# A change to a kernel

A Trainium2 kernel in raw Bass. Each change is traced through the code before it is run; then its result is given, and at the end why.

## The inputs

The reference program's inputs, by name, type and shape:

~~~text
x: float32 [8, 30, 30, 512]
L0_conv_w_q: float32 [512, 512]
L0_conv_b_q: float32 [512]
L0_conv_w_k: float32 [512, 512]
L0_conv_b_k: float32 [512]
L0_conv_w_v: float32 [512, 512]
L0_conv_b_v: float32 [512]
L0_conv_w_o: float32 [512, 512]
L0_conv_b_o: float32 [512]
L0_conv_dist_bias: float32 [60, 8]
L0_conv_dir_bias: float32 [16, 8]
L0_conv_ln1_g: float32 [512]
L0_conv_ln1_b: float32 [512]
L0_conv_w1: float32 [512, 2048]
L0_conv_b1: float32 [2048]
L0_conv_w2: float32 [2048, 512]
L0_conv_b2: float32 [512]
L0_conv_ln2_g: float32 [512]
L0_conv_ln2_b: float32 [512]
~~~

## The kernel

This version passes the check below. Parts that the changes do not touch are left out, as marked.

~~~python
from contextlib import ExitStack
import concourse.bass as bass
from concourse import mybir
F32 = mybir.dt.float32
F32R = mybir.dt.float32r
I32 = mybir.dt.int32
ALU = mybir.AluOpType
ACT = mybir.ActivationFunctionType
P = 128
IMAGES, GRID, D = 8, 30, 512
S = GRID * GRID
NH = 8
DK = D // NH
FF = 2048
KC = D // P
PAIRS = NH // 2
FC = FF // P
LN_EPS = 1e-5
DISTS, DIRS = 60, 16
ROWS = 4
TILE = ROWS * GRID
TILES = -(-GRID // ROWS)
LAST = S - (TILES - 1) * TILE
SPAD = TILES * TILE
HALF = S // 2
SHIFTS = GRID + ROWS * (TILES - 1) + 2
UROWS, UCOLS = SHIFTS + ROWS - 1, 2 * GRID - 1
WINDOW = SHIFTS * GRID
SCALE = DK ** -0.5
def tile_rows(t):
    return TILE if t < TILES - 1 else LAST
def prepare(nc, dram, x_hi, x_lo, wv, v, k_hi1, q_hi2, ident, spread):
    with ExitStack() as ctx:
        def sb(name, shape, dt=F32):
            return ctx.enter_context(nc.sbuf_tensor(name, shape, dt))
        def sem(name):
            return ctx.enter_context(nc.semaphore(name))
        CH = 413
        NCH = UROWS * UCOLS // CH
# ... lines 40 to 44 left out
        u_ps = ctx.enter_context(nc.psum_tensor("u_ps", [P, 4, 512], F32))
# ... lines 46 to 57 left out
        with nc.Block() as block:
            @block.sync
            def _(sp):
                sp.dma_start(table[0:DISTS, :], dram["dist_bias"]).then_inc(table_landed, 16)
                sp.dma_start(table[DISTS:DISTS + DIRS, :], dram["dir_bias"]).then_inc(table_landed, 16)
                sp.dma_start(onehot[:, :], dram["displacement_onehot"]).then_inc(table_landed, 16)
                for i, name in enumerate(("w_q", "w_k")):
                    for k in range(KC):
                        sp.dma_start(qk_split[:, :, i, 1, k].bitcast(F32),
                                     dram[name][k * P:(k + 1) * P, :].rearrange("p (c n) -> p c n", c=PAIRS))\
                          .then_inc(raw_landed[i], 16)
                with sp.Fori(0, KC) as k:
                    sp.dma_start(wv[:, 1, bass.ds(k, 1)].rearrange("p a n -> p (a n)").bitcast(F32),
                                 dram["w_v"][bass.ds(k * P, P), :]).then_inc(raw_landed[2], 16)
                with sp.Fori(0, KC) as k:
                    sp.dma_start(x_lo[:, bass.ds(k, 1)].rearrange("p a n -> p (a n)").bitcast(F32),
                                 dram["x_t"][bass.ds(k * P, P), 0:S]).then_inc(first_x_landed, 16)
                sp.wait_ge(u_copied, NCH)
                for w in range(GRID):
                    sp.dma_start(dram["skew"][:, w].rearrange("h (r c) -> h r c", c=GRID),
                                 u_view[:, :, GRID - 1 - w:2 * GRID - 1 - w]).then_inc(skew_stored, 16)
                sp.wait_ge(skew_stored, 16 * GRID)
            @block.scalar
            def _(act):
                for i in range(2):
                    act.wait_ge(raw_landed[i], 16 * KC)
                    for c in range(PAIRS):
                        nc.scalar.activation(qk_split[:, c, i, 0], qk_split[:, c, i, 1].bitcast(F32),
                                             ACT.Copy).then_inc(w_hi_done, 1)
                act.wait_ge(raw_landed[2], 16 * KC)
                nc.scalar.activation(wv[:, 0], wv[:, 1].bitcast(F32), ACT.Copy).then_inc(w_hi_done, 1)
                act.wait_ge(first_x_landed, 16 * KC)
                for k in range(KC):
                    nc.scalar.activation(x_hi[:, k], x_lo[:, k].bitcast(F32), ACT.Copy).then_inc(x_hi_done, 1)
                act.wait_ge(w_lo_done, 2 * PAIRS)
                act.dma_start(dram["qk_weights"].rearrange("c p n -> p c n"),
                              qk_split[:, :, :, :, :, :].rearrange("p c i s k n -> p c (i s k n)").bitcast(F32)).then_inc(split_stored, 16)
                act.wait_ge(split_stored, 16)
            @block.vector
            def _(dve):
                for j in range(NCH):
                    dve.wait_ge(u_ready, j + 1)
                    nc.vector.tensor_copy(u_sb[:, j * CH:(j + 1) * CH], u_ps[0:NH, j % 4, 0:CH]).then_inc(u_copied, 1)
                n = 0
                for i in range(2):
                    for c in range(PAIRS):
                        n += 1
                        dve.wait_ge(w_hi_done, n)
                        nc.vector.tensor_tensor(qk_split[:, c, i, 1], qk_split[:, c, i, 1].bitcast(F32),
                                                qk_split[:, c, i, 0].bitcast(F32), ALU.subtract).then_inc(w_lo_done, 1)
                dve.wait_ge(w_hi_done, n + 1)
                nc.vector.tensor_tensor(wv[:, 1], wv[:, 1].bitcast(F32), wv[:, 0].bitcast(F32),
                                        ALU.subtract).then_inc(w_lo_done, 1)
                for k in range(KC):
                    dve.wait_ge(x_hi_done, k + 1)
                    nc.vector.tensor_tensor(x_lo[:, k], x_lo[:, k].bitcast(F32), x_hi[:, k].bitcast(F32), ALU.subtract)
            @block.gpsimd
            def _(pool):
                nc.gpsimd.memset(ident[:, :], 0.0).then_inc(constant_step, 1)
                nc.gpsimd.memset(spread[:, :, :], -1.0).then_inc(constant_step, 1)
                pool.wait_ge(constant_step, 2)
                nc.gpsimd.affine_select(out=ident[:, :], in_=ident[:, :], compare_op=ALU.not_equal, fill=1.0,
                                        base=0, pattern=[[-1, TILE]], channel_multiplier=1).then_inc(constant_step, 1)
                flat = spread[:, :, :].rearrange("p a n -> p (a n)")
                nc.gpsimd.affine_select(out=flat, in_=flat, compare_op=ALU.is_ge, fill=0.0, base=0,
                                        pattern=[[1, SPAD]], channel_multiplier=-TILE).then_inc(constant_step, 1)
                pool.wait_ge(constant_step, 4)
                nc.gpsimd.affine_select(out=flat, in_=flat, compare_op=ALU.is_ge, fill=0.0, base=TILE - 1,
                                        pattern=[[-1, SPAD]], channel_multiplier=TILE)
                for t in range(TILES):
                    nc.gpsimd.memset(v[:, t, :, DK:DK + 1], 1.0)
                nc.gpsimd.memset(q_hi2[:, :, S:SPAD].bitcast(F32), 0.0).then_inc(constant_step, 1)
                pool.wait_ge(constant_step, 5)
                nc.gpsimd.memset(k_hi1[DK:DK + TILES, :, :].bitcast(F32), 1.0)
            @block.tensor
            def _(pe):
                pe.wait_ge(table_landed, 48)
                for j in range(NCH):
                    if j >= 4:
                        pe.wait_ge(u_copied, j - 3)
                    nc.tensor.matmul(u_ps[0:NH, j % 4, 0:CH], table[:, :], onehot[:, j * CH:(j + 1) * CH],
                                     start=True, stop=True).then_inc(u_ready, 1)
def attention(nc, dram, images, x_hi, x_lo, wv, v, k_hi1, q_hi2, ident, spread):
    with ExitStack() as ctx:
        def sb(name, shape, dt=F32):
            return ctx.enter_context(nc.sbuf_tensor(name, shape, dt))
        def ps(name):
            return ctx.enter_context(nc.psum_tensor(name, [P, 2, 512], F32))
        def sem(name):
            return ctx.enter_context(nc.semaphore(name))
        STEPS = NH * TILES
        RING = 4
# ... lines 150 to 190 left out
        N = None
        FIRST = [[(N, N, N), (N, 0, N), (1, N, N), (2, N, 3), (4, N, N), (5, N, 6), (7, N, N), (N, N, N)],
                 [(N, N, N), (N, N, N), (N, 0, N), (1, N, N), (2, N, 3), (4, N, 5), (6, N, 7), (N, N, N)]]
        FIRST_V = [[], [], [0, 1], [2, 3], [4, 5], [6, 7], [], []]
        TURN_V = 6
        WEIGHED = [[0, 1, 1, 1, 1, 1, 1, 2], [1, 0, 1, 1, 1, 1, 1, 2]]
        def halves(a):
            return a.rearrange("p (t n) -> p t n", t=2)
        def window(h, rows, top):
            stop = top - S
            return halves(bias[0:rows, h, top:(stop if stop >= 0 else None):-1])
        def projected(h):
            return h // 2 + 1 if h % 2 == 0 and h // 2 + 1 < PAIRS else None
        def each_image(eng, image):
            with eng.Fori(0, images - 1) as b:
                image(b, True)
            image(images - 1, False)
# ... lines 208 to 211 left out
            def _(sp):
                for counted in from_one:
                    sp.sem_inc(counted, 1)
        with nc.Block() as block:
            @block.sync
            def _(sp):
                def load_pair(c):
                    sp.dma_start(w_qk[:, :, :, :, :].rearrange("p i s k n -> p (i s k n)").bitcast(F32),
                                 dram["qk_weights"][c]).then_inc(wqk_landed, 16)
                sp.dma_start(b_qk[:, 0], dram["b_q"]).then_inc(small_landed, 16)
                sp.dma_start(b_qk[:, 1], dram["b_k"]).then_inc(small_landed, 16)
                sp.dma_start(bv[:, :], dram["b_v"].to_broadcast([TILE, D])).then_inc(small_landed, 16)
                load_pair(0)
                for a in range(ROWS):
                    o = (ROWS - 1 - a) * GRID
                    sp.dma_start(bias[a * GRID:(a + 1) * GRID, :, :],
                                 dram["skew"][:, :, o:o + WINDOW].rearrange("h w n -> w h n")).then_inc(bias_landed, 16)
                def image(b, has_next):
                    for c in range(1, PAIRS):
                        sp.wait_ge(qk_ready, b * (2 * PAIRS) + (2 * c + 1))
                        load_pair(c)
                    if has_next:
                        sp.wait_ge(v_ready, b * TILES + (TILES + 1))
                        sp.wait_ge(qk_ready, b * (2 * PAIRS) + (2 * PAIRS + 1))
                        load_pair(0)
                        with sp.Fori(0, KC) as k:
                            sp.dma_start(x_lo[:, bass.ds(k, 1)].rearrange("p a n -> p (a n)").bitcast(F32),
                                         dram["x_t"][bass.ds(k * P, P), bass.ds(b * S + S, S)]).then_inc(x_landed, 16)
                each_image(sp, image)
            @block.gpsimd
            def _(pool):
                def lower_qk(b, h):
                    s, j, r = h % 2, h // 2 % 2, DK * (h % 2)
                    pool.wait_ge(hi_copied, b * NH + (h + 1))
                    nc.gpsimd.tensor_tensor(q_lom[0:DK, s, 0:S], q_f[r:r + DK, j], q_hi2[r:r + DK, s, 0:S].bitcast(F32),
                                            ALU.subtract).then_inc(q_lo_done, 1)
                    pool.wait_ge(q_lo_done, b * NH + (h + 1))
                    nc.gpsimd.tensor_tensor(k_hilo[DK:P, s], k_f[r:r + DK, j], k_hilo[r:r + DK, s].bitcast(F32),
                                            ALU.subtract).then_inc(lo_split, 1)
                    pool.wait_ge(lo_split, b * NH + (h + 2))
                def lower_x(b, k):
                    pool.wait_ge(x_upper_done, b * KC + (k + 1))
                    nc.gpsimd.tensor_tensor(x_lo[:, k], x_lo[:, k].bitcast(F32), x_hi[:, k].bitcast(F32),
                                            ALU.subtract).then_inc(x_split, 1)
                    pool.wait_ge(x_split, b * KC + (k + 2))
                def image(b, has_next):
                    lower_qk(b, 0)
                    for h in range(1, NH):
                        lower_qk(b, h)
                    if has_next:
                        for k in range(KC):
                            lower_x(b, k)
                each_image(pool, image)
            @block.scalar
            def _(act):
                def stage(b, i, c):
                    act.wait_ge(qk_ready, b * (2 * PAIRS) + (2 * c + i + 2))
                    act.wait_ge(lo_split, b * NH + max(2 * c - 1, 1))
                    src = st[0] if c == 0 and i == 1 else s1
                    out = halves(q_f[:, c % 2, S - 1::-1]) if i == 0 else halves(k_f[:, c % 2])
                    nc.scalar.activation(out, src[:, :, 0:HALF], ACT.Identity, bias=b_qk[:, i, c:c + 1],
                                         scale=SCALE if i == 0 else 1.0).then_inc(qk_staged, 1)
                def upper(b, h, part):
                    s, j, r = h % 2, h // 2 % 2, DK * (h % 2)
                    if part == 0:
                        act.wait_ge(qk_staged, b * (2 * PAIRS) + (2 * (h // 2) + 2))
                        act.wait_ge(scores_ready, b * STEPS + (1 + (TILES * (h - 1) if h else 0)))
                        nc.scalar.activation(q_hi2[0:DK, s, 0:S], q_f[r:r + DK, j], ACT.Copy)
                        nc.scalar.activation(k_hilo[0:DK, s], k_f[r:r + DK, j], ACT.Copy).then_inc(head_hi, 1)
                    else:
                        nc.scalar.activation(q_hi2[DK:P, s, 0:S], q_f[r:r + DK, j], ACT.Copy)
                        if r:
                            nc.scalar.activation(k_hilo[DK:P, s], k_f[r:r + DK, j], ACT.Copy)
                        nc.scalar.activation(k_hi1[0:DK, s], k_f[r:r + DK, j], ACT.Copy).then_inc(hi_copied, 1)
                def upper_x(b, k):
                    act.wait_ge(x_landed, b * (KC * 16) + KC * 16)
                    nc.scalar.activation(x_hi[:, k], x_lo[:, k].bitcast(F32), ACT.Copy).then_inc(x_upper_done, 1)
                def exponentials(b, h, t):
                    s = TILES * h + t
                    act.wait_ge(biased, b * STEPS + (s + 2))
                    a = probs[0:tile_rows(t), s % RING]
                    nc.scalar.activation(a, a, ACT.Exp).then_inc(exped, 1)
                def take_context(b, h):
                    act.wait_ge(pv_done, b * STEPS + (TILES * (h + 1) + 1))
                    act.wait_ge(ctx_stored, b * (NH * 32) + (h * 32 + 1))
                    nc.scalar.activation(halves(ctx_sb[:, S - 1::-1]), ct[0:DK + 1, :, 0:HALF], ACT.Copy).then_inc(ctx_copied, 1)
                def store_context(b, h):
                    act.wait_ge(ctx_copied, b * NH + (h + 2))
                    act.dma_start(dram["ctx"][h * DK:(h + 1) * DK, bass.ds(b * S, S)], ctx_sb[0:DK, :]).then_inc(ctx_stored, 16)
                    act.dma_start(dram["sums"][h:h + 1, bass.ds(b * S, S)], ctx_sb[DK:DK + 1, :]).then_inc(ctx_stored, 16)
# ... lines 302 to 304 left out
                def image(b, has_next):
# ... lines 306 to 309 left out
                    for h in range(NH):
                        if h + 1 < NH:
                            upper(b, h + 1, 0)
                        for t in range(TILES):
                            exponentials(b, h, t)
                            if t < 2 and projected(h):
                                stage(b, t, projected(h))
                            if h and t == (0 if projected(h) else 1):
                                take_context(b, h - 1)
                            if t == 2 and h:
                                store_context(b, h - 1)
                            if t == 2 and h + 1 < NH:
                                upper(b, h + 1, 1)
                            if has_next and h == NH - 2 and 3 <= t < 3 + KC:
                                upper_x(b, t - 3)
                    take_context(b, NH - 1)
                    store_context(b, NH - 1)
                each_image(act, image)
                act.wait_ge(ctx_stored, images * NH * 32 + 1)
            @block.vector
            def _(dve):
                def take_v(b, t):
                    dve.wait_ge(v_ready, b * TILES + (t + 2))
                    m = tile_rows(t)
                    nc.vector.tensor_tensor(v[0:m, t, :, 0:DK], st[(t // 2 + 1) % 2][0:m, t % 2, :].rearrange("p (h n) -> p h n", n=DK),
                                            bv[0:m, :].rearrange("p (h n) -> p h n", n=DK), ALU.add).then_inc(v_staged, 1)
                def first_max(b, h, t):
                    top = (SHIFTS - ROWS + 1 - ROWS * t) * GRID + GRID - 1
                    for n in range(2):
                        dve.wait_ge(first_ready, b * (2 * STEPS) + (2 * (TILES * h + t) + n + 1))
                        dve.sem_inc(first_seen, 1)
                        nc.vector.tensor_tensor_reduce(s1[0:TILE, n, 0:HALF], s1[0:TILE, n, 0:HALF], window(h, TILE, top)[:, n],
                                                       1.0, -3e38, ALU.add, ALU.max, half_maxima[:, n, t:t + 1]).then_inc(maxed, 1)
                def join_max(b, h):
                    dve.wait_ge(maxed, b * (2 * STEPS) + 2 * TILES * (h + 1))
                    nc.vector.tensor_tensor(maxima[:, :], half_maxima[:, 0], half_maxima[:, 1], ALU.max).then_inc(max_joined, 1)
                def spread_max(b, h):
                    dve.wait_ge(turned, b * NH + (h + 1))
                    a = s1[0:TILES, 0:1, 0:TILE].to_broadcast([TILES, TILES, TILE])
                    nc.vector.tensor_tensor(q_lom[DK:DK + TILES, h % 2, :].rearrange("p (a n) -> p a n", a=TILES),
                                            a, spread[:, :, :], ALU.mult).then_inc(max_spread, 1)
                def add_bias(b, h, t):
                    s, m = TILES * h + t, tile_rows(t)
                    dve.wait_ge(scores_ready, b * STEPS + (s + 2))
                    if s >= RING:
                        dve.wait_ge(pv_done, b * STEPS + (s - RING + 2))
                    top = ROWS * (TILES - 1 - t) * GRID + S - 1
                    nc.vector.tensor_tensor(halves(probs[0:m, s % RING, :]), st[s % 2][0:m, :, 0:HALF], window(h, m, top),
                                            ALU.add).then_inc(biased, 1)
                dve.wait_ge(small_landed, 48)
                dve.wait_ge(bias_landed, 16 * ROWS)
                def image(b, has_next):
                    dve.wait_ge(pv_done, b * STEPS + 1)
                    for t in range(TILES):
                        for i in FIRST_V[t]:
                            first_max(b, 0, i)
                        if t == TURN_V:
                            spread_max(b, 0)
                        take_v(b, t)
                        if t == TURN_V - 1:
                            join_max(b, 0)
                    for h in range(NH):
                        for t in range(TILES):
                            before, after, between = FIRST[projected(h) is not None][t] if h + 1 < NH else (N, N, N)
                            if t == TILES - 1 and h + 1 < NH:
                                spread_max(b, h + 1)
                            if before is not N:
                                first_max(b, h + 1, before)
                            add_bias(b, h, t)
                            for i in (after, between):
                                if i is not N:
                                    first_max(b, h + 1, i)
                            if t == TILES - 2 and h + 1 < NH:
                                join_max(b, h + 1)
                each_image(dve, image)
            @block.tensor
            def _(pe):
                def project(b, i, c):
# ... lines 388 to 398 left out
                    for k in range(KC):
                        for w, xs in ((0, x_hi), (0, x_lo), (1, x_hi)):
                            for n in range(2):
                                mm = nc.tensor.matmul(out[:, n, 0:HALF], w_qk[:, i, w, k, :],
                                                      xs[:, k, n * HALF:(n + 1) * HALF],
                                                      start=(k == 0 and w == 0 and xs is x_hi),
                                                      stop=(k == KC - 1 and w == 1))
                    mm.then_inc(qk_ready, 1)
                def project_v(b, t, between):
# ... lines 408 to 414 left out
                    for k in range(KC):
                        for xs, w in ((x_hi, 0), (x_hi, 1), (x_lo, 0)):
                            mm = nc.tensor.matmul(st[(t // 2 + 1) % 2][0:m, t % 2, :], xs[:, k, t * TILE:t * TILE + m], wv[:, w, k],
                                                  start=(k == 0 and xs is x_hi and w == 0),
                                                  stop=(k == KC - 1 and xs is x_lo))
                        if k == KC // 2 - 1 and between:
                            first_scores(b, 0, between[0])
                    mm.then_inc(v_ready, 1)
# ... lines 423 to 437 left out
                def turn_max(b, h):
                    pe.wait_ge(max_joined, b * NH + (h + 1))
                    nc.tensor.matmul(s1[0:TILES, 0, 0:TILE], maxima[:, :], ident[:, :], start=True, stop=True)\
                      .then_inc(turned, 1)
# ... lines 442 to 459 left out
                def weigh_values(b, h, t, h_next=None, between=None):
                    m, i = tile_rows(t), TILES * h + t
                    pe.wait_ge(exped, b * STEPS + (i + 1))
                    if t == 0:
                        pe.wait_ge(ctx_copied, b * NH + (h + 1))
                    for n in range(2):
                        mm = nc.tensor.matmul(ct[0:DK + 1, n, 0:HALF], v[0:m, t, h], probs[0:m, i % RING, n * HALF:(n + 1) * HALF],
                                              start=(t == 0), stop=(t == TILES - 1))
                        if n == 0 and between is not N:
                            first_scores(b, h_next, between)
                    mm.then_inc(pv_done, 1)
                def image(b, has_next):
# ... lines 472 to 477 left out
                    for h in range(NH):
                        for t in range(TILES):
                            before, after, between = FIRST[projected(h) is not None][t] if h + 1 < NH else (N, N, N)
                            if t == TILES - 1 and h + 1 < NH:
                                turn_max(b, h + 1)
                            if before is not N:
                                first_scores(b, h + 1, before)
                            scores(b, h, t)
                            late.append((h, t))
                            if t == 0 and projected(h):
                                project(b, 0, projected(h))
                            if after is not N:
                                first_scores(b, h + 1, after)
                            for u in range(WEIGHED[projected(h) is not None][t] if late[1:] else 0):
                                weigh_values(b, *late.pop(0), h + 1, between if not u else N)
                            if t == 1 and projected(h):
                                project(b, 1, projected(h))
                    if has_next:
# ... lines 496 to 500 left out
TOKENS = IMAGES * S
SUB = 120
SUBS = 3
TT = SUB * SUBS
NT = TOKENS // TT
NEWTON = 3
RSQRT_MAGIC = 0x5F3759DF
def feed_forward(nc, dram):
    with ExitStack() as ctx:
        def sb(name, shape, dt=F32):
            return ctx.enter_context(nc.sbuf_tensor(name, shape, dt))
        def ps(name, shape):
            return ctx.enter_context(nc.psum_tensor(name, shape, F32))
        def sem(name):
            return ctx.enter_context(nc.semaphore(name))
        wo = [sb(f"wo_{p}", [P, KC, D], F32R) for p in ("hi", "lo")]
        w1 = [sb(f"w1_{p}", [P, KC, FF], F32R) for p in ("hi", "lo")]
        w2 = [sb(f"w2_{p}", [P, FC, D], F32R) for p in ("hi", "lo")]
        bo_row, g1_row, be1_row, g2_row, be2_row = (sb(n, [SUB, D]) for n in ("bo_row", "g1_row", "be1_row", "g2_row", "be2_row"))
        b1_col = sb("b1_col", [P, FC])
        g1_col = sb("g1_col", [P, KC])
# ... lines 522 to 525 left out
        z_ps = ps("z_ps", [P, SUBS, 512])
        weights = [("w_o", wo, 0, KC), ("w1", w1, 0, KC // 2), ("w1", w1, KC // 2, KC)]
        weights += [("w2", w2, f, f + KC) for f in range(0, FC, KC)]
        weights_landed = [sem(f"weights_landed{n}") for n in range(len(weights))]
        weights_hi = sem("weights_hi")
        weights_lo = sem("weights_lo")
# ... lines 532 to 540 left out
        c_inv = sb("c_inv", [P, 2, TT])
        res = sb("res", [SUB, 2, SUBS, D])
        parts_t = [[sb(f"parts_{p}_{e}", [P, KC, TT], F32R) for p in ("hi", "lo")] for e in range(2)]
        g = sb("g", [P, 2, TT])
# ... lines 545 to 555 left out
        x_landed = [sem("x_landed_even"), sem("x_landed_odd")]
        x_biased = sem("x_biased")
        z_ready = sem("z_ready")
        z_taken = sem("z_taken")
        ln_step = sem("ln_step")
        ln_passed = sem("ln_passed")
        normed1 = sem("normed1")
        normed2 = sem("normed2")
        turned = sem("turned2")
        turn_staged = sem("turn_staged")
        a_hi = sem("a_hi")
        a_split = sem("a_split")
        h_ready = sem("h_ready")
        g_done = sem("g_done")
        h_hi = sem("h_hi")
        h_split = sem("h_split")
        y_step = sem("y_step")
        y_taken = sem("y_taken")
        scaled = sem("scaled")
        residual_ready = sem("residual_ready")
        out_ready = sem("out_ready")
        out_stored = [sem("out_stored_even"), sem("out_stored_odd")]
        LN_OPS = SUBS * 2 + 3 + 3 * NEWTON
        CONTEXT_AT, OUT_AT, NORM_AT, TURN_AT = 2, 6, 8, 13
        TURNED = [[]] * TURN_AT + [[0, 1, 2], [3]] + [[]] * (FC - TURN_AT - 2)
        TAKEN = [[]] * TURN_AT + [[0, 1], [2, 3]] + [[]] * (FC - TURN_AT - 2)
        def tiles(eng, front, body, tail):
            front(0, 0, 0)
            body(0, 0, 0, False, True)
            with eng.Fori(0, (NT - 2) // 2) as u:
                body(u * 2 + 1, u, 1, True, True)
                body(u * 2 + 2, u + 1, 0, True, True)
            body(NT - 1, (NT - 1) // 2, 1, True, False)
            tail(NT - 1, 1)
        def nothing(*_):
            return None
        with nc.Block() as block:
            @block.sync
            def _(sp):
                def load_context(t, c):
                    if c == 0:
                        sp.wait_ge(a_split, t * KC)
                    sp.wait_ge(ctx_split, t * KC + (c - 1 if c >= 2 else 0))
                    sp.sem_inc(sp_passed, 1)
                    sp.dma_start(c_raw[:, c % 2], dram["ctx"][c * P:(c + 1) * P, bass.ds(t * TT, TT)])\
                      .then_inc(ctx_landed[c % 2], 16)
                    for i in range(2):
                        sp.dma_start(c_inv[i * DK:(i + 1) * DK, c % 2],
                                     dram["inverse"][2 * c + i:2 * c + i + 1, bass.ds(t * TT, TT)].to_broadcast([DK, TT]))\
                          .then_inc(ctx_landed[c % 2], 16)
                def load_x(t, u, e):
                    sp.wait_ge(out_stored[e], u * 16)
                    sp.dma_start(res[:, e], dram["x"][bass.ds(t * TT, TT), :].rearrange("(s p) n -> p s n", p=SUB))\
                      .then_inc(x_landed[e], 16)
                def load_weights(n):
                    name, to, begin, end = weights[n]
                    with sp.Fori(begin, end) as k:
                        sp.dma_start(to[1][:, bass.ds(k, 1)].rearrange("p a n -> p (a n)").bitcast(F32),
                                     dram[name][bass.ds(k * P, P), :]).then_inc(weights_landed[n], 16)
                def front(t, u, e):
                    sp.dma_start(sums[:, :], dram["sums"].rearrange("h (a n) -> (h a) n", a=P // NH)).then_inc(sums_landed, 16)
                    load_weights(0)
                    for row, name in ((bo_row, "b_o"), (g1_row, "ln1_g"), (be1_row, "ln1_b"), (g2_row, "ln2_g"),
                                      (be2_row, "ln2_b"), (b2_row, "b2")):
                        sp.dma_start(row[:, :], dram[name].to_broadcast([SUB, D])).then_inc(rows_landed, 16)
                    for col, name in ((b1_col, "b1"), (g1_col, "ln1_g_col"), (be1_col, "ln1_b_col")):
                        sp.dma_start(col[:, :], dram[name]).then_inc(rows_landed, 16)
                    load_x(t, u, e)
                    sp.wait_ge(inverted, 1)
                    sp.dma_start(dram["inverse"].rearrange("h (a n) -> (h a) n", a=P // NH), sums[:, :])\
                      .then_inc(inverse_stored, 16)
                    load_weights(1)
                    sp.wait_ge(inverse_stored, 16)
                    load_context(t, 0)
                    load_context(t, 1)
                    load_weights(2)
                    load_context(t, 2)
                    load_context(t, 3)
                    for n in range(3, len(weights)):
                        load_weights(n)
                def store(t, e):
                    sp.wait_ge(out_ready, t + 1)
                    sp.dma_start(dram["out"][bass.ds(t * TT, TT), :].rearrange("(s p) n -> p s n", p=SUB), res[:, e])\
                      .then_inc(out_stored[e], 16)
                def body(t, u, e, has_prev, has_next):
                    if has_next:
                        for c in range(KC):
                            load_context(t + 1, c)
                    if has_prev:
                        store(t - 1, 1 - e)
                    if has_next:
                        load_x(t + 1, u + e, 1 - e)
                tiles(sp, front, body, store)
                sp.wait_ge(out_stored[0], NT // 2 * 16)
                sp.wait_ge(out_stored[1], NT // 2 * 16)
            @block.gpsimd
            def _(pool):
                def divide_context(t, e):
                    for c in range(KC):
                        pool.wait_ge(ctx_landed[c % 2], (t * 2 + (c // 2 + 1)) * 48)
                        nc.gpsimd.tensor_tensor(c_raw[:, c % 2], c_raw[:, c % 2], c_inv[:, c % 2], ALU.mult).then_inc(divided, 1)
                        pool.wait_ge(ctx_hi, t * KC + (c + 1))
                        nc.gpsimd.tensor_tensor(parts_t[e][1][:, c], c_raw[:, c % 2], parts_t[e][0][:, c].bitcast(F32),
                                                ALU.subtract).then_inc(ctx_split, 1)
                def bias_x(u, e):
                    pool.wait_ge(x_landed[e], (u + 1) * 16)
                    for s in range(SUBS):
                        nc.gpsimd.tensor_tensor(res[:, e, s], res[:, e, s], bo_row[:, :], ALU.add).then_inc(x_biased, 1)
                def scale_and_shift(n, e, g_row, b_row, done):
                    for s in range(SUBS):
                        nc.gpsimd.tensor_tensor(res[:, e, s], res[:, e, s], g_row[:, :], ALU.mult).then_inc(scaled, 1)
                    pool.wait_ge(scaled, n * SUBS + SUBS)
                    for s in range(SUBS):
                        i = nc.gpsimd.tensor_tensor(res[:, e, s], res[:, e, s], b_row[:, :], ALU.add)
                    i.then_inc(done, 1)
                def body(t, u, e, has_prev, has_next):
                    if has_next:
                        divide_context(t + 1, 1 - e)
                    if has_prev:
                        pool.wait_ge(normed2, t * SUBS)
                        scale_and_shift(t * 2, 1 - e, g2_row, be2_row, out_ready)
                    if has_next:
                        bias_x(u + e, 1 - e)
                        pool.wait_ge(turned, t * KC + 2 * KC)
                        scale_and_shift(t * 2 + 1, 1 - e, g1_row, be1_row, residual_ready)
                def first(t, u, e):
                    nc.gpsimd.memset(ident[:, :], 0.0).then_inc(ident_set, 1)
                    pool.wait_ge(ident_set, 1)
                    nc.gpsimd.affine_select(out=ident[:, :], in_=ident[:, :], compare_op=ALU.not_equal, fill=1.0,
                                            base=0, pattern=[[-1, SUB]], channel_multiplier=1).then_inc(ident_set, 1)
                    pool.wait_ge(rows_landed, 16 * 9)
                    nc.gpsimd.tensor_tensor(be1_row[:, :], be1_row[:, :], b2_row[:, :], ALU.add).then_inc(rows_added, 1)
                    divide_context(t, e)
                    bias_x(u, e)
                    pool.wait_ge(rows_added, 1)
                    pool.wait_ge(turned, KC)
                    scale_and_shift(0, e, g1_row, be1_row, residual_ready)
                def tail(t, e):
                    pool.wait_ge(normed2, NT * SUBS)
                    scale_and_shift(2 * NT - 1, e, g2_row, be2_row, out_ready)
                tiles(pool, first, body, tail)
            @block.scalar
            def _(act):
                def weights_upper(n):
                    _, to, begin, end = weights[n]
                    act.wait_ge(weights_landed[n], (end - begin) * 16)
                    nc.scalar.activation(to[0][:, begin:end], to[1][:, begin:end].bitcast(F32), ACT.Copy).then_inc(weights_hi, 1)
                def context_upper(t, e, c):
                    act.wait_ge(divided, t * KC + (c + 1))
                    nc.scalar.activation(parts_t[e][0][:, c], c_raw[:, c % 2], ACT.Copy).then_inc(ctx_hi, 1)
                def take_turned(t, e, c):
                    act.wait_ge(turned, t * KC + (c + 1))
                    if c < 2:
                        act.wait_ge(ctx_split, t * KC + KC)
                    else:
                        act.wait_ge(a_split, t * KC + (c - 1))
                    nc.scalar.activation(c_raw[:, c % 2], z_ps[:, c % SUBS, 0:TT], ACT.Identity, bias=be1_col[:, c:c + 1],
                                         scale=g1_col[:, c:c + 1]).then_inc(turn_staged, 1)
                    act.wait_ge(turn_staged, t * KC + (c + 1))
                    nc.scalar.activation(parts_t[e][0][:, c], c_raw[:, c % 2], ACT.Copy).then_inc(a_hi, 1)
                def gelu(t, f):
                    act.wait_ge(h_ready, t * FC + (f + 1))
                    act.wait_ge(h_split, t * FC + (f - 1 if f >= 2 else 0))
                    nc.scalar.activation(g[:, f % 2], h_ps[:, f % 2, 0:TT], ACT.Gelu, bias=b1_col[:, f:f + 1])\
                      .then_inc(g_done, 1)
                    act.wait_ge(y_step, t * FC + (f - 1 if f >= 2 else 0))
                    act.wait_ge(g_done, t * FC + (f + 1))
                    nc.scalar.activation(h_t[0][:, f % 2], g[:, f % 2], ACT.Copy).then_inc(h_hi, 1)
                def front(t, u, e):
                    for n in range(2):
                        weights_upper(n)
                    context_upper(t, e, 0)
                    context_upper(t, e, 1)
                    weights_upper(2)
                    context_upper(t, e, 2)
                    context_upper(t, e, 3)
                    for n in range(3, len(weights)):
                        weights_upper(n)
                    act.wait_ge(rows_landed, 16 * 9)
                    for c in range(KC):
                        take_turned(t, e, c)
                def body(t, u, e, has_prev, has_next):
                    for f in range(FC):
                        gelu(t, f)
                        if CONTEXT_AT <= f < CONTEXT_AT + KC and has_next:
                            context_upper(t + 1, 1 - e, f - CONTEXT_AT)
                        for c in TAKEN[f] if has_next else ():
                            take_turned(t + 1, 1 - e, c)
                tiles(act, front, body, nothing)
            @block.vector
            def _(dve):
                def then(i, q, n):
                    i.then_inc(ln_step, 1)
                    dve.wait_ge(ln_step, q * LN_OPS + n)
                def moments(q, e, s):
                    then(nc.vector.bn_stats(stats[:, :], res[:, e, s]), q, 2 * s + 1)
                    dve.sem_inc(ln_passed, 1)
                    then(nc.vector.bn_aggr(mean_var[:, s, :], stats[:, :]), q, 2 * s + 2)
                def inverse_roots(q):
                    n = 2 * SUBS
                    bits = root[:, :].bitcast(I32)
                    then(nc.vector.tensor_scalar(var[:, :], mean_var[:, :, 1], LN_EPS, None, ALU.add), q, n + 1)
                    then(nc.vector.tensor_scalar(bits, var[:, :].bitcast(I32), 1, None, ALU.logical_shift_right), q, n + 2)
                    then(nc.vector.tensor_scalar(bits, bits, -1.0, float(RSQRT_MAGIC), ALU.mult, ALU.add), q, n + 3)
                    n += 3
                    for _ in range(NEWTON):
                        then(nc.vector.tensor_tensor(step[:, :], root[:, :], root[:, :], ALU.mult), q, n + 1)
                        then(nc.vector.scalar_tensor_tensor(out=step[:, :], in0=step[:, :], scalar=-0.5, in1=var[:, :],
                                                            op0=ALU.mult, op1=ALU.mult), q, n + 2)
                        then(nc.vector.scalar_tensor_tensor(out=root[:, :], in0=step[:, :], scalar=1.5, in1=root[:, :],
                                                            op0=ALU.add, op1=ALU.mult), q, n + 3)
                        n += 3
                def normalise(e, done):
                    for s in range(SUBS):
                        nc.vector.tensor_scalar(res[:, e, s], res[:, e, s], mean_var[:, s, 0:1], root[:, s:s + 1],
                                                ALU.subtract, ALU.mult).then_inc(done, 1)
                def take_z(t, e, s):
                    dve.wait_ge(x_biased, t * SUBS + (s + 1))
                    dve.wait_ge(z_ready, t * SUBS + (s + 1))
                    nc.vector.tensor_tensor(res[:, e, s], z_ps[0:SUB, s, :], res[:, e, s], ALU.add).then_inc(z_taken, 1)
                    dve.wait_ge(z_taken, t * SUBS + (s + 1))
                def a_lower(t, e, c):
                    dve.wait_ge(a_hi, t * KC + (c + 1))
                    nc.vector.tensor_tensor(parts_t[e][1][:, c], c_raw[:, c % 2], parts_t[e][0][:, c].bitcast(F32),
                                            ALU.subtract).then_inc(a_split, 1)
                def h_lower(t, f):
                    dve.wait_ge(h_hi, t * FC + (f + 1))
                    nc.vector.tensor_tensor(h_t[1][:, f % 2], g[:, f % 2], h_t[0][:, f % 2].bitcast(F32),
                                            ALU.subtract).then_inc(h_split, 1)
                def take_y(t, e):
                    dve.wait_ge(residual_ready, t + 1)
                    dve.wait_ge(y_step, t * FC + FC)
                    for s in range(SUBS):
                        nc.vector.tensor_tensor(res[:, e, s], y_ps[0:SUB, s, :], res[:, e, s], ALU.add).then_inc(y_taken, 1)
                def weights_lower(n):
                    dve.wait_ge(weights_hi, n + 1)
                    _, to, begin, end = weights[n]
                    nc.vector.tensor_tensor(to[1][:, begin:end], to[1][:, begin:end].bitcast(F32),
                                            to[0][:, begin:end].bitcast(F32), ALU.subtract).then_inc(weights_lo, 1)
                def front(t, u, e):
                    dve.wait_ge(sums_landed, 16)
                    nc.vector.reciprocal(sums[:, :], sums[:, :]).then_inc(inverted, 1)
                    for n in range(3):
                        weights_lower(n)
                    for s in range(SUBS):
                        take_z(0, 0, s)
                        moments(0, 0, s)
                        if s < 2:
                            weights_lower(3 + s)
                    inverse_roots(0)
                    normalise(0, normed1)
                    for c in range(KC):
                        a_lower(0, 0, c)
                def body(t, u, e, has_prev, has_next):
                    for f in range(FC):
                        h_lower(t, f)
                        if not has_prev and f in (1, 3):
                            weights_lower(5 + f // 2)
                        if has_prev:
                            if f == 0:
                                dve.wait_ge(y_taken, t * SUBS)
                            if f < SUBS:
                                moments(t * 2, 1 - e, f)
                            if f == SUBS:
                                inverse_roots(t * 2)
                                normalise(1 - e, normed2)
                        if has_next:
                            if NORM_AT <= f < NORM_AT + SUBS:
                                take_z(t + 1, 1 - e, f - NORM_AT)
                                moments(t * 2 + 1, 1 - e, f - NORM_AT)
                            if f == NORM_AT + SUBS:
                                inverse_roots(t * 2 + 1)
                                normalise(1 - e, normed1)
                            for c in TAKEN[f]:
                                a_lower(t + 1, 1 - e, c)
                    take_y(t, e)
                def tail(t, e):
                    dve.wait_ge(y_taken, NT * SUBS)
                    for s in range(SUBS):
                        moments(NT * 2 - 1, e, s)
                    inverse_roots(NT * 2 - 1)
                    normalise(e, normed2)
                tiles(dve, front, body, tail)
            @block.tensor
            def _(pe):
                PASSES = ((0, 0), (0, 1), (1, 0))
                def project_out(t, e, s):
                    if s == 0:
                        pe.wait_ge(ctx_split, t * KC + KC)
                        pe.wait_ge(turn_staged, t * KC)
                    for k in range(KC):
                        for x, w in PASSES:
                            mm = nc.tensor.matmul(z_ps[0:SUB, s, :], parts_t[e][x][:, k, s * SUB:(s + 1) * SUB], wo[w][:, k, :],
                                                  start=(k + x + w == 0), stop=(k == KC - 1 and x == 1))
                    mm.then_inc(z_ready, 1)
                def turn(t, e, c):
                    if c == 0:
                        pe.wait_ge(normed1, t * SUBS + SUBS)
                    if c >= SUBS:
                        pe.wait_ge(turn_staged, t * KC + (c - SUBS + 1))
                    for s in range(SUBS):
                        mm = nc.tensor.transpose(z_ps[:, c % SUBS, s * SUB:(s + 1) * SUB], res[:, e, s, c * P:(c + 1) * P],
                                                 ident[:, :])
                    mm.then_inc(turned, 1)
                def widen(t, e, f):
                    if f == 0:
                        pe.wait_ge(a_split, t * KC + KC)
                    pe.wait_ge(g_done, t * FC + (f - 1 if f >= 2 else 0))
                    for k in range(KC):
                        for x, w in ((0, 0), (1, 0), (0, 1)):
                            mm = nc.tensor.matmul(h_ps[:, f % 2, 0:TT], w1[w][:, k, f * P:(f + 1) * P], parts_t[e][x][:, k, :],
                                                  start=(k + x + w == 0), stop=(k == KC - 1 and w == 1))
                    mm.then_inc(h_ready, 1)
                def narrow(t, f, first_tile):
                    pe.wait_ge(h_split, t * FC + (f + 1))
                    if first_tile and f % KC == 0:
                        pe.wait_ge(weights_lo, 4 + f // KC)
                    if f == 0:
                        pe.wait_ge(y_taken, t * SUBS)
                    for s in range(SUBS):
                        for x, w in PASSES:
                            mm = nc.tensor.matmul(y_ps[0:SUB, s, :], h_t[x][:, f % 2, s * SUB:(s + 1) * SUB], w2[w][:, f, :],
                                                  start=(f + x + w == 0), stop=(f == FC - 1 and x == 1))
                    mm.then_inc(y_step, 1)
                def front(t, u, e):
                    pe.wait_ge(weights_lo, 1)
                    for s in range(SUBS):
                        project_out(0, 0, s)
                    pe.wait_ge(ident_set, 2)
                    for c in range(KC):
                        turn(0, 0, c)
                def body(t, u, e, has_prev, has_next):
                    for f in range(FC):
                        if not has_prev and f == 0:
                            pe.wait_ge(weights_lo, 3)
                        widen(t, e, f)
                        for c in TURNED[f] if has_next else ():
                            turn(t + 1, 1 - e, c)
                        if f:
                            narrow(t, f - 1, not has_prev)
                        if OUT_AT <= f < OUT_AT + SUBS and has_next:
                            project_out(t + 1, 1 - e, f - OUT_AT)
                    narrow(t, FC - 1, not has_prev)
                tiles(pe, front, body, nothing)
def build(nc, dram, images=IMAGES):
    with ExitStack() as ctx:
        def sb(name, shape, dt=F32):
            return ctx.enter_context(nc.sbuf_tensor(name, shape, dt))
# ... lines 904 to 916 left out
def displacement_onehot():
    import numpy as np
    r, c = np.indices((UROWS, UCOLS))
    dh = (GRID + 1 - r).astype(np.float64)
    dw = (GRID - 1 - c).astype(np.float64)
    dist = np.minimum(np.sqrt(dh ** 2 + dw ** 2).astype(np.int64), DISTS - 1)
    direction = ((np.arctan2(dh, dw) + np.pi) / (2.0 * np.pi) * DIRS).astype(np.int64) % DIRS
    direction = np.where((dh == 0) & (dw == 0), 0, direction)
    out = np.zeros((DISTS + DIRS, r.size), np.float32)
    out[dist.ravel(), np.arange(r.size)] = 1.0
    out[DISTS + direction.ravel(), np.arange(r.size)] = 1.0
    return out
def kernel(**inputs):
# ... lines 930 to 932 left out
    def given(name):
        return np.ascontiguousarray(inputs[name if name == "x" else "L0_conv_" + name])
    def columns(name):
        return np.ascontiguousarray(given(name).reshape(-1, P).T)
# ... lines 937 to 947 left out
    dram = {name: nc.dram_tensor(name, a.shape, mybir.dt.from_np(a.dtype), kind="ExternalInput").ap()
            for name, a in arrays.items()}
    for name, shape in (("skew", (NH, GRID, UROWS * GRID)), ("qk_weights", (PAIRS, P, 4 * KC * P)),
                        ("ctx", (D, TOKENS)), ("sums", (NH, TOKENS)), ("inverse", (NH, TOKENS))):
        dram[name] = nc.dram_tensor(name, shape, F32, kind="Internal").ap()
    dram["out"] = nc.dram_tensor("out", (TOKENS, D), F32, kind="ExternalOutput").ap()
# ... lines 954 to 957 left out
~~~

## The check

Each version is built for the chip and then run in the instruction-level simulator with its race detector on. The run must end, and the outputs must be finite and agree with the reference within bounds. A version can fail by a data race, a semaphore race, a deadlock, NaN or inf, wrong values, a read of memory that it has not written, or a refusal by the build. The simulator fills memory that was never written with NaN and refuses most reads of bytes that still belong to an earlier tile.

## Change 1, to the kernel above

~~~diff
--- before.py
+++ after.py
@@ -574,6 +574,7 @@
         scaled = sem("scaled")
         residual_ready = sem("residual_ready")
         out_ready = sem("out_ready")
+        last_ready = sem("last_ready")
         out_stored = [sem("out_stored_even"), sem("out_stored_odd")]
         LN_OPS = SUBS * 2 + 3 + 3 * NEWTON
         CONTEXT_AT, OUT_AT, NORM_AT, TURN_AT = 2, 6, 8, 13
@@ -587,6 +588,13 @@
                 body(u * 2 + 2, u + 1, 0, True, True)
             body(NT - 1, (NT - 1) // 2, 1, True, False)
             tail(NT - 1, 1)
+        def scale_and_shift(eng, ops, n, e, g_row, b_row, done):
+            for s in range(SUBS):
+                ops.tensor_tensor(res[:, e, s], res[:, e, s], g_row[:, :], ALU.mult).then_inc(scaled, 1)
+            eng.wait_ge(scaled, n * SUBS + SUBS)
+            for s in range(SUBS):
+                i = ops.tensor_tensor(res[:, e, s], res[:, e, s], b_row[:, :], ALU.add)
+            i.then_inc(done, 1)
         def nothing(*_):
             return None
         with nc.Block() as block:
@@ -633,8 +641,8 @@
                     load_context(t, 3)
                     for n in range(3, len(weights)):
                         load_weights(n)
-                def store(t, e):
-                    sp.wait_ge(out_ready, t + 1)
+                def store(t, e, ready, n):
+                    sp.wait_ge(ready, n)
                     sp.dma_start(dram["out"][bass.ds(t * TT, TT), :].rearrange("(s p) n -> p s n", p=SUB), res[:, e])\
                       .then_inc(out_stored[e], 16)
                 def body(t, u, e, has_prev, has_next):
@@ -642,10 +650,12 @@
                         for c in range(KC):
                             load_context(t + 1, c)
                     if has_prev:
-                        store(t - 1, 1 - e)
+                        store(t - 1, 1 - e, out_ready, t)
                     if has_next:
                         load_x(t + 1, u + e, 1 - e)
-                tiles(sp, front, body, store)
+                def tail(t, e):
+                    store(t, e, last_ready, 1)
+                tiles(sp, front, body, tail)
                 sp.wait_ge(out_stored[0], NT // 2 * 16)
                 sp.wait_ge(out_stored[1], NT // 2 * 16)
             @block.gpsimd
@@ -661,23 +671,16 @@
                     pool.wait_ge(x_landed[e], (u + 1) * 16)
                     for s in range(SUBS):
                         nc.gpsimd.tensor_tensor(res[:, e, s], res[:, e, s], bo_row[:, :], ALU.add).then_inc(x_biased, 1)
-                def scale_and_shift(n, e, g_row, b_row, done):
-                    for s in range(SUBS):
-                        nc.gpsimd.tensor_tensor(res[:, e, s], res[:, e, s], g_row[:, :], ALU.mult).then_inc(scaled, 1)
-                    pool.wait_ge(scaled, n * SUBS + SUBS)
-                    for s in range(SUBS):
-                        i = nc.gpsimd.tensor_tensor(res[:, e, s], res[:, e, s], b_row[:, :], ALU.add)
-                    i.then_inc(done, 1)
                 def body(t, u, e, has_prev, has_next):
                     if has_next:
                         divide_context(t + 1, 1 - e)
                     if has_prev:
                         pool.wait_ge(normed2, t * SUBS)
-                        scale_and_shift(t * 2, 1 - e, g2_row, be2_row, out_ready)
+                        scale_and_shift(pool, nc.gpsimd, t * 2, 1 - e, g2_row, be2_row, out_ready)
                     if has_next:
                         bias_x(u + e, 1 - e)
                         pool.wait_ge(turned, t * KC + 2 * KC)
-                        scale_and_shift(t * 2 + 1, 1 - e, g1_row, be1_row, residual_ready)
+                        scale_and_shift(pool, nc.gpsimd, t * 2 + 1, 1 - e, g1_row, be1_row, residual_ready)
                 def first(t, u, e):
                     nc.gpsimd.memset(ident[:, :], 0.0).then_inc(ident_set, 1)
                     pool.wait_ge(ident_set, 1)
@@ -689,11 +692,8 @@
                     bias_x(u, e)
                     pool.wait_ge(rows_added, 1)
                     pool.wait_ge(turned, KC)
-                    scale_and_shift(0, e, g1_row, be1_row, residual_ready)
-                def tail(t, e):
-                    pool.wait_ge(normed2, NT * SUBS)
-                    scale_and_shift(2 * NT - 1, e, g2_row, be2_row, out_ready)
-                tiles(pool, first, body, tail)
+                    scale_and_shift(pool, nc.gpsimd, 0, e, g1_row, be1_row, residual_ready)
+                tiles(pool, first, body, nothing)
             @block.scalar
             def _(act):
                 def weights_upper(n):
@@ -800,17 +800,17 @@
                     for s in range(SUBS):
                         take_z(0, 0, s)
                         moments(0, 0, s)
-                        if s < 2:
-                            weights_lower(3 + s)
                     inverse_roots(0)
                     normalise(0, normed1)
+                    for n in range(3, 4):
+                        weights_lower(n)
                     for c in range(KC):
                         a_lower(0, 0, c)
                 def body(t, u, e, has_prev, has_next):
                     for f in range(FC):
                         h_lower(t, f)
-                        if not has_prev and f in (1, 3):
-                            weights_lower(5 + f // 2)
+                        if not has_prev and f in (1, 3, 5):
+                            weights_lower(4 + f // 2)
                         if has_prev:
                             if f == 0:
                                 dve.wait_ge(y_taken, t * SUBS)
@@ -835,6 +835,9 @@
                         moments(NT * 2 - 1, e, s)
                     inverse_roots(NT * 2 - 1)
                     normalise(e, normed2)
+                    dve.wait_ge(scaled, (NT * 2 - 1) * SUBS)
+                    dve.wait_ge(normed2, NT * SUBS)
+                    scale_and_shift(dve, nc.vector, NT * 2 - 1, e, g2_row, be2_row, last_ready)
                 tiles(dve, front, body, tail)
             @block.tensor
             def _(pe):
~~~

### Trace

1. The diff by hunk.
 - A new semaphore `last_ready` in `feed_forward`.
 - `scale_and_shift` moves from the pool block to function scope, taking `eng, ops`. It touches `res`, a gain row, a shift row, `scaled` and `done`.
 - The SP `store` takes the semaphore and the count. The body calls `store(t - 1, 1 - e, out_ready, t)`; a new SP `tail` waits for `last_ready` at 1.
 - Pool: the local function and `tail` go; the three remaining calls pass `pool, nc.gpsimd`; the tail is `nothing`.
 - DVE front: `weights_lower(3)` moves behind `normalise(0, normed1)`; `weights_lower(4)` leaves the front.
 - DVE body: f in (1, 3, 5) runs `weights_lower(4 + f // 2)`.
 - DVE tail: two waits, then `scale_and_shift` on `nc.vector`, incrementing `scaled` and `last_ready`.

2. Is every weight group still lowered exactly once and in order? `weights` has w_o (0), w1 halves (1, 2) and w2 for f = 0, 4, 8, 12 (3 to 6), so seven groups. The front does 0, 1, 2 and then 3. The body at t=0 does 4+0=4, 4+1=5 and 4+2=6. The `weights_lo` values are 4 after group 3, then 5, 6 and 7. All increments come from DVE in program order, so each value still names the same group.

3. Do the PE waits still name the right group? `pe.wait_ge(weights_lo, 4 + f // KC)` asks 4 at f=0 (group 3), 5 at f=4 (group 4), 6 at f=8 (group 5) and 7 at f=12 (group 6). The wait of 3 before `widen(0, 0, 0)` covers both w1 halves. Values match data.

4. Can moving the groups later make a cycle? In the front, `weights_lower(3)` needs `weights_hi` at 4. ACT runs every `weights_upper` before its first `take_turned`, and those depend only on SP's loads and the context steps. Those steps need SP, Pool and ACT; `load_context` for c = 2, 3 waits on `ctx_split` 1 and 2 from Pool. The DVE dependency they have, `inverted`, is met at the head of DVE's front. `a_lower` then waits for `a_hi`, fed by PE's `turn` after `normed1` at 3, which DVE has issued before group 3. The front cannot lock.

5. In the body, t=0: PE issues `widen(f)` and then `narrow(f - 1)`. `narrow(0)` runs at f=1 and needs 4, reached in the front. `narrow(4)` runs at f=5 and needs 5, given after `h_lower(0, 1)`. `narrow(8)` needs 6, given after `h_lower(0, 3)`. `narrow(12)` needs 7, given after `h_lower(0, 5)`. `h_lower(0, 5)` needs `h_hi` at 6, hence `gelu(5)`, which needs `widen(5)` and `y_step` at 4, meaning `narrow(3)`. PE reaches `narrow(3)` at f=4, with no wait on groups 4 to 6, and `widen(5)` comes before `narrow(4)`. No cycle appears. Only `not has_prev` takes this branch, so the Fori body is untouched.

6. Did the removed front calls order anything between the `moments` calls? `bn_stats` for s=1 rewrites `stats`, which `bn_aggr` for s=0 read. `then` waits for `ln_step` after each, so `bn_aggr` has completed first. `take_z` waits for its own `z_taken`. Nothing leaned on the removed instructions.

7. The lowering itself: `to[1]` is read and rewritten in place after `weights_hi` at n+1, so ACT has read it. PE's first read of each w2 group follows step 3's wait. The later place loses no ordering.

8. Next, the `scaled` counts. NT = 7200/360 = 20. Pool calls n=0 in `first`; body 0 calls n=1; body 1 calls 2 and 3; body 10 calls 20 and 21; body 18 calls 36 and 37; body 19 calls 38 only. That is 39 calls, 117 increments. DVE's `dve.wait_ge(scaled, (NT * 2 - 1) * SUBS)` is 39·3 = 117, so all of Pool's increments precede DVE's three. Inside the function DVE waits for 39·3+3 = 120, which only its own three can complete.

9. Could DVE's increments meet a Pool wait wrongly? Pool's last wait on `scaled` is n=38: 38·3+3 = 117. DVE adds nothing before seeing 117, so the first 117 are always Pool's, and Pool's wait for 117 is already true by then. Pool's passing of that wait has no explicit edge to DVE's increments. However, the increments of the two engines are totally ordered, and an at-least wait cannot be falsified by a larger value. No different set of increments can satisfy it, though a stricter detector could object to the missing edge; this is the residual doubt.

10. Data on `res[:, 1]` in the DVE tail. Its producers are `take_y(19, 1)`, `moments`, and `normalise(e, normed2)`. `normed2` counts 3 for each of bodies 1 to 19 and 3 in the tail, 60 in all; `dve.wait_ge(normed2, NT * SUBS)` is 60. The Trainium skill says a Vector read-after-write needs a semaphore, and this wait supplies it. The multiply then feeds the add through the wait for 120.

11. Does Pool still touch the slot? Its body 19 call uses `1 - e` = 0. Its last use of slot 1 was n=37, ending in `residual_ready` = 20, which `take_y` waits for with t + 1 = 20. The slots do not meet.

12. Who wrote `g2_row` and `be2_row` for DVE? SP loads them under `rows_landed`; Pool waits for `16 * 9` in `first` before any scaling. Pool's later `residual_ready` and `scaled` increments carry that order to DVE, and DVE waits for both. Neither row is rewritten; only `be1_row` receives `b2_row`.

13. Operand legality: `nc.vector.tensor_tensor` with two fp32 SBUF inputs of 120 partitions, ALU mult and add. All begin at the tensors' partition 0, the same quadrant, so the Vector hang over quadrants named in the Trainium skill does not arise.

14. `i.then_inc(done, 1)` marks only the third add, while SP's store reads all three rows. The adds for s=0 and s=1 precede it on DVE, whose queue the Trainium skill gives as strict FIFO, with the drain of one op before the next starts. `last_ready` at 1 therefore follows all three writes.

15. SP counts: old `store(t - 1, ...)` waited for `out_ready` t; the new call passes t. Pool increments `out_ready` in bodies 1 to 19, giving 19, and SP's last such wait is 19. The final store waits for `last_ready` 1 and increments `out_stored[1]`, so the closing waits of 10·16 hold for both parities. `nothing` accepts Pool's tail arguments.

16. Forecast: the lowering order, the counts and the final store all close. The riskiest new access is DVE's increment of `scaled`, shared with Pool, closed by `dve.wait_ge(scaled, (NT * 2 - 1) * SUBS)`. A pass is expected; the shared semaphore is the main way this could be wrong.

Verdict before the run: it passes the check (chance of passing: 81 in 100).

### Result

The version passed the check.

## Why change 1 passed

A near version failed with a semaphore race:

~~~text
SemaphoreRace: DVE (I-7705) increments semaphore 181:out_ready from 19 to 20 and is not ordered after SP (I-5974)'s wait for it >= 19, which can be met by Pool (I-6213) (incremented it to 19) and also by this update: on hardware the wait may pass after either.
~~~

From that version to this one (the hunks that bear on the fault; 3 others are left out):

~~~diff
--- before.py
+++ after.py
@@ -575,4 +575,5 @@
         residual_ready = sem("residual_ready")
         out_ready = sem("out_ready")
+        last_ready = sem("last_ready")
         out_stored = [sem("out_stored_even"), sem("out_stored_odd")]
         LN_OPS = SUBS * 2 + 3 + 3 * NEWTON
@@ -632,14 +633,15 @@
                     sp.dma_start(dram["inverse"].rearrange("h (a n) -> (h a) n", a=P // NH), sums[:, :])\
                       .then_inc(inverse_stored, 16)
+                    load_weights(1)
                     sp.wait_ge(inverse_stored, 16)
                     load_context(t, 0)
                     load_context(t, 1)
-                    load_weights(1)
+                    load_weights(2)
                     load_context(t, 2)
                     load_context(t, 3)
-                    for n in range(2, len(weights)):
+                    for n in range(3, len(weights)):
                         load_weights(n)
-                def store(t, e):
-                    sp.wait_ge(out_ready, t + 1)
+                def store(t, e, ready, n):
+                    sp.wait_ge(ready, n)
                     sp.dma_start(dram["out"][bass.ds(t * TT, TT), :].rearrange("(s p) n -> p s n", p=SUB), res[:, e])\
                       .then_inc(out_stored[e], 16)
@@ -649,8 +651,10 @@
                             load_context(t + 1, c)
                     if has_prev:
-                        store(t - 1, 1 - e)
+                        store(t - 1, 1 - e, out_ready, t)
                     if has_next:
                         load_x(t + 1, u + e, 1 - e)
-                tiles(sp, front, body, store)
+                def tail(t, e):
+                    store(t, e, last_ready, 1)
+                tiles(sp, front, body, tail)
                 sp.wait_ge(out_stored[0], NT // 2 * 16)
                 sp.wait_ge(out_stored[1], NT // 2 * 16)
@@ -830,5 +838,5 @@
                     dve.wait_ge(scaled, (NT * 2 - 1) * SUBS)
                     dve.wait_ge(normed2, NT * SUBS)
-                    scale_and_shift(dve, nc.vector, NT * 2 - 1, e, g2_row, be2_row, out_ready)
+                    scale_and_shift(dve, nc.vector, NT * 2 - 1, e, g2_row, be2_row, last_ready)
                 tiles(dve, front, body, tail)
             @block.tensor
~~~

The change gives the last tile's scale and shift to DVE, so two engines now finish output tiles. The easiest break was the completion count that SP reads before storing.

The near version passed `out_ready` to DVE's call. Pool raises `out_ready` to 19 with the last shift add of its call n=38. DVE's tail waits for `dve.wait_ge(scaled, (NT * 2 - 1) * SUBS)`, that is 117, and for `normed2` at 60. The 117th `scaled` increment is a Pool multiply that precedes those shift adds, so neither wait orders DVE after Pool's `out_ready` increment. DVE's increment is not ordered after SP's wait for 19 either. That wait, made before storing tile 18, could then be met by DVE's increment, as the message says of DVE (I-7705) and Pool (I-6213).

Here DVE increments `last_ready`. `store(t - 1, 1 - e, out_ready, t)` sees only Pool's increments, and `store(t, e, last_ready, 1)` sees only DVE's one.

`scaled` is still shared, but there the wait for 117 puts DVE's increments after all 39·3 of Pool's, so they cannot be the ones that meet Pool's wait for 117. The deciding rule for an at-least wait: an increment that the wait did not count, but that could also meet it in place of a counted one, must be ordered after that wait, or after the increments that the wait counted. The `scaled` case is safe by the second of these.

The trace in hindsight. The forecast was right. Step 15 holds the decisive count: SP's last `out_ready` wait is 19, and the final store reads `last_ready`. It never says that a shared `out_ready` would race; step 16 names `scaled` as the riskiest access instead. Steps 8 and 9 recount correctly (117, then 120), and the pass settles step 9's doubt about the missing edge as far as the checker goes.

Step 14 is false in "the drain of one op before the next starts": the Trainium skill calls the drain a start-to-start gap, not a data-visibility fence, and says a next op that is not held starts earlier. The drain therefore does not show that the third add's `last_ready` covers the first two writes; the strict FIFO queue, which step 14 also names, does. Step 10 wrongly lists `moments` among the producers of `res[:, 1]`: `moments` only reads `res` and writes `stats` and `mean_var`. The wait for `normed2` at 60 is unaffected.

To carry over. When the last trip of a job moves to another engine, check for each semaphore both engines would raise whether the new engine's increments are ordered after the old engine's final increment of that same semaphore, or else after the waits they could meet; a wait on an earlier step's count does not order them.
